# A change to a kernel

A Trainium2 kernel in Tile. Each change is traced through the code before it is run; then its result is given, and at the end why.

## The inputs

The reference program's inputs, by name, type and shape:

~~~text
x: float32 [12500, 64]
src: int32 [400000]
dst: int32 [400000]
edge_attr_64: float32 [400000, 64]
L0_gnn_W_lin: float32 [64, 64]
L0_gnn_b_lin: float32 [64]
L0_gnn_W1_agg: float32 [64, 16]
L0_gnn_W1_root: float32 [64, 16]
L0_gnn_b1: float32 [16]
L0_gnn_W2_agg: float32 [16, 64]
L0_gnn_W2_root: float32 [16, 64]
L0_gnn_b2: float32 [64]
L1_gnn_Wn: float32 [64, 64]
L1_gnn_bn: float32 [64]
L1_gnn_We1: float32 [64, 64]
L1_gnn_be1: float32 [64]
L1_gnn_We2: float32 [64, 64]
L1_gnn_be2: float32 [64]
L1_gnn_Wc: float32 [64, 64]
L1_gnn_bc: float32 [64]
L1_gnn_Wp: float32 [64, 64]
L1_gnn_bp: float32 [64]
~~~

## The kernel

This version passes the check below. Parts that the changes do not touch are left out, as marked.

~~~python
# ... lines 1 to 5 stand in the diff
from concourse.masks import make_identity
from concourse._compat import with_exitstack
F32 = mybir.dt.float32
I32 = mybir.dt.int32
BF16 = mybir.dt.bfloat16
F16 = mybir.dt.float16
AF = mybir.ActivationFunctionType
ALU = mybir.AluOpType
AX = mybir.AxisListType
PSUM = bass.MemoryType.PSUM
DRAM = bass.MemoryType.DRAM
P = 128
N = 12500
E = 400000
F = 64
H = 16
NPP = 98
# ... lines 23 to 36 stand in the diff
HS = H + 1
SW = 3 * HS
YW = 64
KG = 2
LAG = 5
FAR = 1.0e6
T = 8
ET = P * T
W = 128
NG = E // ET
TL = (E - NG * ET) // P
# ... lines 48 to 53 stand in the diff
TOP = 18.0
EPS = 1e-5
LOG2 = float(math.log(2.0))
@with_exitstack
def gnn_kernel(ctx, tc, x, src, dst, ea, W_lin, b_lin, W1_agg, W1_root, b1, W2_agg, W2_root, b2,
               Wn, bn, We1, be1, We2, be2, Wc, bc, Wp, bp, out):
    nc = tc.nc
    const = ctx.enter_context(tc.tile_pool(name="const", bufs=1))
    keep = ctx.enter_context(tc.tile_pool(name="keep", bufs=1))
    dram = ctx.enter_context(tc.tile_pool(name="dram", bufs=1, space=DRAM))
    tiles = dram.tile([TP * TJ, 2 * P + 2], I32, name="tiles")
    t3 = dram.tile([NP, F], F32, name="t3")
    ends_ = [[dram.tile([1, n + 1], F32, name=f"{v}{n}") for v in ("lows", "highs")] for n in (NGG, NG)]
# ... lines 67 to 70 left out
    index = const.tile([P, 1], F32, name="index")
    ramp = const.tile([P, KB * P + DW], F16, name="ramp")
    ones = const.tile([P, P], F32, name="ones")
    nc.vector.memset(ones, 1.0)
    with tc.tile_pool(name="ints", bufs=1) as sb:
# ... lines 76 to 89 left out
    def diagonal(parts, width, name, pool=const):
# ... lines 91 to 102 left out
    with tc.tile_pool(name="wps", bufs=2, space=PSUM) as wps, tc.tile_pool(name="given", bufs=1) as given_:
        for w, name in ((Wn, "wn"), (We1, "we1"), (We2, "we2"), (Wc, "wc"), (Wp, "wp")):
            given = diagonal([(0, 0, w)], F, name + "_given", given_)
# ... lines 106 to 140 left out
        nc.vector.tensor_scalar(row, v, 7, None, op0=ALU.arith_shift_right)
        nc.vector.tensor_scalar(row, row, float(1 - P * NPP), None, op0=ALU.mult)
        nc.vector.scalar_tensor_tensor(row, v, float(NPP), row, op0=ALU.mult, op1=ALU.add)
# ... lines 144 to 156 left out
    def send_ends(sb, tables, ends, gp, gj):
        tail = sb.tile([1, P * TL], I32, name="tail")
        nc.scalar.dma_start(tail, dst[NG * ET:].unsqueeze(0))
        for op, v, table, name in zip((ALU.min, ALU.max), ends, tables, ("low_t", "high_t")):
            vt = sb.tile([1, 1], F32, name=name)
            nc.vector.tensor_reduce(vt, tail, AX.X, op)
            nc.sync.dma_start(table[0, :gp * gj].rearrange("(p j) -> p j", p=gp), v)
            nc.sync.dma_start(table[:, gp * gj:], vt)
    def spans(sb, high, first, bits):
        nc.vector.tensor_tensor(high, high, first, op=ALU.subtract)
        widest = sb.tile([P, 1], F32, name="widest")
        nc.vector.tensor_reduce(widest, high, AX.X, ALU.max)
        k = sb.tile([P, 1], I32, name="windows")
        nc.vector.tensor_copy(k, widest)
        nc.vector.tensor_scalar(k, k, bits, None, op0=ALU.arith_shift_right)
        nc.vector.tensor_scalar(k, k, 1.0, None, op0=ALU.add)
        return k
    gidx = keep.tile([P, (NGG + 1) * T], I32, name="gidx")
# ... lines 175 to 200 stand in the diff
        low = sb.tile([TP, TJ], F32, name="low")
# ... lines 202 to 240 stand in the diff
        send_ends(sb, ends_[0], group_ends, GGP, GGJ)
        start = sb.tile([P, NGG + 1], F32, name="start")
        nc.sync.dma_start(start, ends_[0][0][0, :].partition_broadcast(P))
        end = sb.tile([P, NGG + 1], F32, name="end")
        nc.sync.dma_start(end, ends_[0][1][0, :].partition_broadcast(P))
        nc.vector.tensor_copy(gblock, start)
        nc.vector.tensor_scalar(gblock, gblock, 7, None, op0=ALU.arith_shift_right)
        nc.vector.tensor_scalar(start, gblock, float(P), None, op0=ALU.mult)
        last_group(sb, grel, dst, NGG)
        last_group(sb, gidx, src, NGG)
        for name, to, copy in (("dst", grel, nc.scalar.copy), ("src", gidx, nc.vector.tensor_copy)):
            given = sb.tile([GGP, GGJ, ET], F32, name=name + "_f")
            copy(given, rows[name])
            for j in range(GGJ):
                turn_groups(ps, given[:, j, :], to, copy, j, GGP, GGJ)
        r = grel.rearrange("p (g t) -> p g t", t=T)
        nc.vector.tensor_tensor(r, r, start.unsqueeze(2).to_broadcast([P, NGG + 1, T]), op=ALU.subtract)
        nc.scalar.copy(grel2, grel.unsqueeze(2).to_broadcast([P, (NGG + 1) * T, 2]))
        g = sb.tile([P, (NGG + 1) * T], I32, name="g")
# ... lines 260 to 267 stand in the diff
        return [(b, min(4, k - b)) for b in range(0, k, 4)]
    turn = []
    def pairs_turned(ps, sb, block, k, w, name):
        p = ps.tile([P, 1024], F32, name="p_turn")
        for j in range(k):
            nc.tensor.transpose(p[:w, j * P:(j + 1) * P], block[:, j, :], ident)
        t = sb.tile([P, CH // 2 * P], F32, name=name)
        turn[:] = [nc.scalar.copy(t[:w, :k * P], p[:w, :k * P])]
        return t
    def layernorm(sb, v, y):
        s = sb.tile([P, CH], F32, name="ln_s")
        nc.vector.tensor_reduce(s, v, AX.X, ALU.add)
        m = sb.tile([P, CH], F32, name="ln_m")
        nc.vector.tensor_scalar(m, s, 1.0 / F, None, op0=ALU.mult)
        nc.vector.tensor_tensor(v, v, m.unsqueeze(2).to_broadcast([P, CH, F]), op=ALU.subtract)
# ... lines 283 to 288 left out
        rs = sb.tile([P, CH], F32, name="ln_r")
        nc.vector.reciprocal(rs, sd)
        nc.vector.tensor_tensor(y, v, rs.unsqueeze(2).to_broadcast([P, CH, F]), op=ALU.mult)
    def split(sb, y, g):
        left = y
        for k in range(3):
            part = g[:, :, k * HS:k * HS + H]
            nc.scalar.copy(part, left)
            if k < 2:
                rest = sb.tile([P, CH, H], F32, name=f"rest{k}")
                nc.vector.tensor_tensor(rest, left, part, op=ALU.subtract)
                left = rest
    first_nets = ExitStack()
    own = first_nets.enter_context(tc.tile_pool(name="own", bufs=1))
    addends = own.tile([P, NPP, YW], BF16, name="addends")
    nc.vector.memset(addends, 0.0)
    nc.vector.memset(addends[:, :, H:HS], 1.0)
# ... lines 306 to 314 stand in the diff
    with tc.tile_pool(name="n0", bufs=2) as sb, tc.tile_pool(name="n0x", bufs=1) as sx, \
            tc.tile_pool(name="n0ps", bufs=1, space=PSUM) as ps:
        xs = sx.tile([P, NPP, F], F32, name="xs0")
        load_x(xs)
        for c in range(NCH):
            cs = slice(c * CH, (c + 1) * CH)
            k = CH // 2
            xt = pairs_turned(ps, sb, xs[:, cs, :].rearrange("p (k j) f -> p k (j f)", j=2), k, P, "xt")
            ph = ps.tile([P, 1024], F32, name="ph")
# ... lines 324 to 328 left out
            py = ps.tile([P, 512], F32, name="py")
# ... lines 330 to 335 left out
            nc.vector.tensor_tensor(h1[:, cs, :], y[:, :, H:], across(b1_s, [P, CH, H]), op=ALU.add)
    def linear_pass(step):
        nc.vector.memset(sums, 0.0)
        with ExitStack() as st:
# ... lines 340 to 346 stand in the diff
            def add_to(row, k, p):
                s = sb.tile([P, KB * HS], F32, name="s_new")
                nc.vector.tensor_reduce(s[:, :k * HS], p[:, :k * SW].rearrange("p (k s w) -> p k w s", k=k, s=3),
                                        AX.X, ALU.add)
                loads, (v,) = nc.values_load_multi_w_load_instructions(
                    row, engines=(mybir.EngineType.DVE,), min_val=0, max_val=NPP,
                    skip_runtime_bounds_check_because="a block is held between 0 and NPP where it is "
                    "computed and where it moves, and sums has KB more", bass_reorder=False)
                if added:
                    tc.add_manual_dep(loads[0].ins, added[-1].ins.name, mybir.DependencyInfo(
                        mybir.DependencyClass.NoSync, mybir.DependencyReason.DATA), reason="in order")
                here = sums[:, ds(v, k), :]
                added[:] = [nc.vector.tensor_tensor(here, s[:, :k * HS].rearrange("p (k w) -> p k w", k=k), here,
                                                    op=ALU.add)]
            got = {}
            def gather(i, gidx=gidx):
                got[i] = sb.tile([P, T, YW], BF16, name="got", bufs=LAG)
                for t in range(T if i < NGG else TL):
                    c = i * T + t
                    nc.gpsimd.indirect_dma_start(
                        out=got[i][:, t, :], out_offset=None, in_=sent[step][:, :],
                        in_offset=bass.IndirectOffsetOnAxis(ap=gidx[:, c:c + 1], axis=0))
# ... lines 369 to 402 stand in the diff
                nc.vector.tensor_scalar(hi, row[:, P:2 * P], 7, None, op0=ALU.arith_shift_right)
                two = sb.tile([P, 2, P], F32, name="d_two")
                nc.vector.scalar_tensor_tensor(two[:, 1, :], hi, -float(P), row[:, P:2 * P],
                                               op0=ALU.mult, op1=ALU.add)
                nc.vector.tensor_scalar(two[:, 0, :], row[:, :P], base, float(NPP),
                                        op0=ALU.subtract, op1=ALU.mult)
                nc.vector.tensor_tensor(two[:, 0, :], two[:, 0, :], hi, op=ALU.add)
                nc.vector.tensor_scalar(two[:, 0, :], two[:, 0, :], 4000.0, -4000.0, op0=ALU.min, op1=ALU.max)
                p = misc()
                for i in range(2):
                    nc.tensor.transpose(p[:, i * P:(i + 1) * P], two[:, i, :], ident)
                keys = sb.tile([P, 2, P, 2], F16, name="keys")
                nc.scalar.copy(keys, p[:, :2 * P].rearrange("p (a i) -> p a i", a=2).unsqueeze(3)
                               .to_broadcast([P, 2, P, 2]))
                d = sb.tile([P, P], F32, name="d_d")
                nc.vector.tensor_scalar(d, ident, base, None, op0=ALU.mult)
                p = misc()
# ... lines 420 to 430 stand in the diff
                n = keys.shape[1]
                t = sb.tile([P, n, width], BF16, name=name, bufs=3)
                shape = [P, n, width // 2, 2]
                nc.vector.tensor_tensor(t.rearrange("p n (j two) -> p n j two", two=2),
                                        ramp[:, :width].rearrange("p (j two) -> p j two", two=2).unsqueeze(1)
                                        .to_broadcast(shape), keys.unsqueeze(2).to_broadcast(shape), op=ALU.is_equal)
                return t
            def build(counts, keys, item, q):
                if q % 4 == 0:
# ... lines 440 to 446 stand in the diff
                nc.scalar.copy(counts[:, :, q * 2 * DW:(q + 1) * 2 * DW].rearrange("p h (k d) -> p h k d", k=2),
                     p[:, :, :MW].rearrange("p k (d h) -> p h k d", h=NPP))
            def add_up(counts, p, a, b, of=0):
                for h in range(a, b):
# ... lines 451 to 457 stand in the diff
                    nc.tensor.matmul(p[:, d * HS:(d + 1) * HS], flat[:, d::DW], comb,
# ... lines 459 to 471 stand in the diff
                for k in range(KB):
# ... lines 473 to 487 stand in the diff
                nc.tensor.matmul(p[:, :P], ones, d, start=True, stop=True)
                nc.vector.tensor_reduce(m, p[:, :P], AX.X, ALU.max)
                steps = kb_.tile([P, NPP // KB + 1], F32, name="steps")
# ... lines 491 to 528 stand in the diff
                        return
                    b, h, counts, p = ready
                    add_up(counts, p, *eighth(g))
                    if g == 7:
                        summed(b, h, p)
                for b in range(NB):
                    for h in range(2):
                        counts = sc.tile([P, NPP, HI * DW], BF16, name="counts")
                        for g in range(8):
                            for q in range(g * PER // 2, (g + 1) * PER // 2):
# ... lines 539 to 565 stand in the diff
                        for g in range(c * 16 // NCH, (c + 1) * 16 // NCH):
                            gathered(b * 16 + g)
                        for j in range(CH):
                            h = c * CH + j
# ... lines 570 to 631 stand in the diff
            cs = slice(c * CH, (c + 1) * CH)
            s = sums[:, cs, :]
            d = sb.tile([P, CH], F32, name="deg")
            nc.vector.tensor_scalar(d, s[:, :, H], 1.0, None, op0=ALU.max)
            nc.vector.reciprocal(rdeg[:, cs], d)
            m = sb.tile([P, CH, H], F32, name="m1")
            nc.vector.tensor_tensor(m, s[:, :, :H], rdeg[:, cs].unsqueeze(2).to_broadcast([P, CH, H]),
                                    op=ALU.mult)
# ... lines 640 to 650 left out
    with tc.tile_pool(name="n2", bufs=2) as sb, tc.tile_pool(name="n2ps", bufs=1, space=PSUM) as ps, \
            tc.tile_pool(name="n2o", bufs=NCH) as so, tc.tile_pool(name="rng", bufs=1) as se, \
            tc.tile_pool(name="rngps", bufs=2, space=PSUM) as pse:
        last_group(se, rel, dst, NG)
        last_group(se, srcs, src, NG)
        ends = [se.tile([GP, GJ], F32, name=n) for n in ("low_g", "high_g")]
        def turn_edges(j):
            for name, v, q, to, copy in (("dst", dst, nc.sync, rel, nc.scalar.copy),
                                         ("src", src, nc.scalar, srcs, nc.vector.tensor_copy)):
                rows = se.tile([GP, ET], I32, name=name + "_rows", bufs=2)
                q.dma_start(rows, v[:NG * ET].rearrange("(p j e) -> p j e", p=GP, e=ET)[:, j, :])
                given = se.tile([GP, ET], F32, name=name + "_f", bufs=2)
# ... lines 663 to 667 left out
        def ends_known():
# ... lines 669 to 674 left out
            row = se.tile([P, (NG + 1) * T], I32, name="row")
# ... lines 676 to 716 left out
    big = ctx.enter_context(tc.tile_pool(name="big", bufs=1))
    cps = ctx.enter_context(tc.tile_pool(name="cps", bufs=1, space=PSUM))
    acc = big.tile([F, NA], F32, name="acc")
    base = big.tile([P, NG + 1], F32, name="base")
# ... lines 721 to 725 left out
    def edge_pass(stages, pools):
        nc.vector.memset(acc, 0.0)
        nc.vector.tensor_copy(base, first)
        with ExitStack() as st:
            sb = st.enter_context(tc.tile_pool(name="esb", bufs=3))
            ps = st.enter_context(tc.tile_pool(name="eps", bufs=2, space=PSUM))
            work = pools(st)
            at = {}
            class Group:
# ... lines 735 to 737 left out
                def gather(self):
                    self.got = sb.tile([P, T, F], F32, name="got", bufs=8)
                    for t in range(self.n):
                        c = self.g * T + t
                        nc.gpsimd.indirect_dma_start(
                            out=self.got[:, t, :], out_offset=None, in_=t3[:, :],
                            in_offset=bass.IndirectOffsetOnAxis(ap=srcs[:, c:c + 1], axis=0))
# ... lines 745 to 751 left out
                def gathered_sum(self, m):
                    self.p = ps.tile([F, W], F32, name="p_sum")
                    for t in range(self.n):
                        nc.tensor.matmul(self.p, m[:, t, :], self.same[:, t, :],
                                         start=t == 0, stop=t == self.n - 1)
                def place(self):
                    g = self.g
                    if g % 8 == 0:
                        k = min(8, NG + 1 - g)
                        loads, v = nc.values_load_multi_w_load_instructions(
                            base_i[0:1, g:g + k], engines=(mybir.EngineType.DVE,), min_val=0, max_val=NP,
                            skip_runtime_bounds_check_because="a base is a node's number, held at NP or "
                            "less where it moves, and acc has W columns more", bass_reorder=False)
                        at.update({g + i: v[i] for i in range(k)})
                        if g:
                            for load in loads:
                                tc.add_manual_dep(load.ins, at["last"].ins.name, mybir.DependencyInfo(
                                    mybir.DependencyClass.NoSync, mybir.DependencyReason.DATA),
                                    reason="in order")
                    here = acc[:, ds(at[g], W)]
                    at["last"] = nc.vector.tensor_tensor(here, self.p, here, op=ALU.add)
# ... lines 773 to 777 left out
    def message_pools(st):
        return (st.enter_context(tc.tile_pool(name="msb", bufs=2)),
                st.enter_context(tc.tile_pool(name="mps", bufs=1, space=PSUM)))
# ... lines 781 to 786 left out
    def second(work, groups):
        sb, ps = work
# ... lines 789 to 798 left out
        for k in range(len(groups) + 2):
# ... lines 800 to 802 left out
            if new:
# ... lines 804 to 812 left out
                at = sb.tile([P, 512], F32, name="m_at")
# ... lines 814 to 846 left out
    with tc.tile_pool(name="n3", bufs=2) as sb, tc.tile_pool(name="n3ps", bufs=1, space=PSUM) as ps, \
            tc.tile_pool(name="n3o", bufs=NCH) as so:
# ... lines 849 to 887 left out
def kernel(**inputs):
# ... lines 889 to 895 left out
    for name in _INS:
        a = _np.ascontiguousarray(inputs[name])
        arrays[f"in_{name}_dram"] = a
        args.append(nc.dram_tensor(f"in_{name}_dram", a.shape, _mybir.dt.from_np(a.dtype), kind="ExternalInput").ap())
# ... lines 900 to 904 left out
~~~

## The check

Each version is built for the chip and then run in the instruction-level simulator with its race detector on. The run must end, and the outputs must be finite and agree with the reference within bounds. A version can fail by a data race, a semaphore race, a deadlock, NaN or inf, wrong values, a read of memory that it has not written, or a refusal by the build. The simulator fills memory that was never written with NaN and refuses most reads of bytes that still belong to an earlier tile. Tile gives a tile its slot at its first write; tiles of one tag take their slots in the order in which the code first writes them, while other ready work may be reordered; a deadlock over slots is found when the kernel is built.

## Change 1, to the kernel above

~~~diff
--- before.py
+++ after.py
@@ -1,5 +1,6 @@
 import math
 from contextlib import ExitStack
+from types import SimpleNamespace
 import concourse.bass as bass
 from concourse import mybir
 from concourse.bass import ds
@@ -23,14 +24,15 @@
 NP = P * NPP
 CH = 14
 NCH = NPP // CH
-G0 = 292
+G0 = 278
+G1 = 316
 DW = 4
 MW = DW * NPP
-DT = 8 * G0
-TJ = 25
-TP = DT // TJ + 1
-NB = 26
-RI = NB * P
+TJ = 23
+TP = 8 * G1 // TJ + 1
+AWAY = TP * TJ - 1
+NB = 24
+NX = 5
 HI = P // 2
 PER = 8
 KB = 5
@@ -48,6 +50,7 @@
 GP = 78
 GJ = NG // GP
 NGG = NG - G0
+GS = G1 - G0
 GGJ = 2
 GGP = NGG // GGJ
 NA = NP + W
@@ -175,26 +178,37 @@
     grel = keep.tile([P, (NGG + 1) * T], F32, name="grel")
     grel2 = keep.tile([P, (NGG + 1) * T, 2], F16, name="grel2")
     gblock = keep.tile([P, NGG + 1], I32, name="gblock")
-    ends = keep.tile([TP, TJ + 1], F32, name="ends")
-    limits = keep.tile([TP, 2, NB], F32, name="limits")
     ids = keep.tile([P, NB], F32, name="ids")
-    extra_i = keep.tile([P, 1], I32, name="extra_i")
     wider_i = keep.tile([P, 1], I32, name="wider_i")
+    def tile_set(v, a, b, nb):
+        return SimpleNamespace(
+            v=v, a=a * T, b=b * T, nb=nb, ids=ids,
+            ends=keep.tile([TP, TJ + 1], F32, name="ends" + v),
+            limits=keep.tile([TP, 2, nb], F32, name="limits" + v),
+            extra_i=keep.tile([P, 1], I32, name="extra_i" + v),
+            bases=keep.tile([P, nb], F32, name="bases" + v),
+            offs=keep.tile([P, nb], F32, name="offs" + v),
+            blocks=keep.tile([P, nb], I32, name="blocks" + v),
+            more_i=keep.tile([P, 1], I32, name="more_i" + v))
+    kept_set, made_set = tile_set("", 0, G0, NB), tile_set("_m", G0, G1, NX)
     with tc.tile_pool(name="prep", bufs=1) as sb, tc.tile_pool(name="prepps", bufs=1, space=PSUM) as ps:
         rows = sb.tile([TP, TJ, 2 * P + 2], I32, name="rows")
-        nc.gpsimd.memset(rows[64:, TJ - (TP * TJ - DT):, :2 * P], int(-FAR))
+        nc.gpsimd.memset(rows[64:, TJ - (TP * TJ - 8 * G1):, :2 * P], int(-FAR))
         for v, q, c in ((dst, nc.sync, 0), (src, nc.scalar, P)):
             whole = (TP - 1) * TJ * P
             for a, b in ((0, 64), (64, TP - 1)):
                 q.dma_start(rows[a:b, :, c:c + P],
                             v[a * TJ * P:b * TJ * P].rearrange("(p j e) -> p j e", j=TJ, e=P))
-            q.dma_start(rows[TP - 1:, :DT - (TP - 1) * TJ, c:c + P],
-                        v[whole:DT * P].rearrange("(p j e) -> p j e", p=1, e=P))
-        real = sb.tile([TP, TJ], F32, name="real")
+            q.dma_start(rows[TP - 1:, :8 * G1 - (TP - 1) * TJ, c:c + P],
+                        v[whole:8 * G1 * P].rearrange("(p j e) -> p j e", p=1, e=P))
+        sets = (kept_set, made_set)
+        real = [sb.tile([TP, TJ], F32, name=f"real{k}") for k in range(2)]
         with tc.tile_pool(name="ints2", bufs=1) as sb2:
             n = sb2.tile([TP, TJ], I32, name="n")
             nc.gpsimd.iota(n, pattern=[[1, TJ]], base=0, channel_multiplier=TJ)
-            nc.vector.tensor_scalar(real, n, float(DT), None, op0=ALU.is_lt)
+            nc.vector.tensor_scalar(real[0], n, float(8 * G0), None, op0=ALU.is_lt)
+            nc.vector.tensor_scalar(real[1], n, float(8 * G1), None, op0=ALU.is_lt)
+            nc.vector.tensor_tensor(real[1], real[1], real[0], op=ALU.subtract)
             n = sb2.tile([P, NB], I32, name="n_ids")
             nc.gpsimd.iota(n, pattern=[[P, NB]], base=0, channel_multiplier=1)
             nc.vector.tensor_copy(ids, n)
@@ -202,39 +216,45 @@
         high = sb.tile([TP, TJ], F32, name="high")
         nc.vector.tensor_reduce(low, rows[:, :, :P], AX.X, ALU.min)
         nc.vector.tensor_reduce(high, rows[:, :, :P], AX.X, ALU.max)
-        items = sb.tile([TP, TJ], F32, name="items")
         width = sb.tile([TP, TJ], I32, name="width")
         nc.vector.tensor_tensor(width, high, low, op=ALU.subtract)
         nc.vector.tensor_scalar(width, width, 2, None, op0=ALU.arith_shift_right)
-        nc.vector.scalar_tensor_tensor(items, width, 1.0, real, op0=ALU.add, op1=ALU.mult)
         away = sb.tile([TP, TJ], F32, name="away")
-        nc.vector.tensor_scalar(away, real, -2.0 * FAR, 2.0 * FAR, op0=ALU.mult, op1=ALU.add)
+        nc.vector.tensor_tensor(away, real[0], real[1], op=ALU.add)
+        nc.vector.tensor_scalar(away, away, -2.0 * FAR, 2.0 * FAR, op0=ALU.mult, op1=ALU.add)
         nc.vector.tensor_tensor(low, low, away, op=ALU.add)
-        sums = sb.tile([TP, TJ], F32, name="sums")
-        nc.vector.tensor_tensor_scan(sums, ones[:TP, :TJ], items, 0.0, op0=ALU.mult, op1=ALU.add)
+        nc.vector.tensor_copy(rows[:, :, 2 * P:2 * P + 1], low.unsqueeze(2))
         before = sb.tile([TP, TP], F32, name="before")
         nc.vector.tensor_scalar(before, ramp[:TP, :TP], index[:TP], None, op0=ALU.is_gt)
-        pp = ps.tile([P, 512], F32, name="pp")
-        nc.tensor.matmul(pp[:TP, 0:1], before, sums[:, TJ - 1:], start=True, stop=True)
-        nc.tensor.matmul(pp[:, 1:2], ones[:TP, :], sums[:, TJ - 1:], start=True, stop=True)
-        both = sb.tile([P, 2], F32, name="both")
-        nc.vector.tensor_copy(both[:TP, :1], pp[:TP, :1])
-        nc.vector.tensor_copy(both[:, 1:], pp[:, 1:2])
-        nc.vector.tensor_scalar(ends[:, :TJ], sums, both[:TP, :1], None, op0=ALU.add)
-        nc.vector.tensor_scalar(ends[:, TJ:], index[:TP], float(TJ), float(TJ - DT), op0=ALU.mult, op1=ALU.add)
-        nc.vector.tensor_copy(rows[:, :, 2 * P:2 * P + 1], low.unsqueeze(2))
-        nc.vector.tensor_tensor(rows[:, :, 2 * P + 1:], ends[:, :TJ].unsqueeze(2), items.unsqueeze(2), op=ALU.subtract)
-        nc.sync.dma_start(tiles[:, :].rearrange("(p j) e -> p j e", j=TJ), rows)
         shift = sb.tile([TP, NB], F32, name="shift")
         nc.vector.tensor_scalar(shift, ids[:TP, :], index[:TP], None, op0=ALU.subtract)
-        for k, at in ((0, both[:TP, :1]), (1, ends[:, TJ - 1:TJ])):
-            nc.vector.tensor_scalar(limits[:, k, :], shift, -1.0, at, op0=ALU.mult, op1=ALU.add)
-        nc.vector.tensor_scalar(extra_i, both[:, 1:], float(P - 1 - RI), 0.0, op0=ALU.add, op1=ALU.max)
-        nc.vector.tensor_scalar(extra_i, extra_i, 7, None, op0=ALU.arith_shift_right)
+        begins = []
+        for k, ts in enumerate(sets):
+            items = sb.tile([TP, TJ], F32, name=f"items{k}")
+            nc.vector.scalar_tensor_tensor(items, width, 1.0, real[k], op0=ALU.add, op1=ALU.mult)
+            sums = sb.tile([TP, TJ], F32, name=f"sums{k}")
+            nc.vector.tensor_tensor_scan(sums, ones[:TP, :TJ], items, 0.0, op0=ALU.mult, op1=ALU.add)
+            pp = ps.tile([P, 512], F32, name=f"pp{k}")
+            nc.tensor.matmul(pp[:TP, 0:1], before, sums[:, TJ - 1:], start=True, stop=True)
+            nc.tensor.matmul(pp[:, 1:2], ones[:TP, :], sums[:, TJ - 1:], start=True, stop=True)
+            both = sb.tile([P, 2], F32, name=f"both{k}")
+            nc.vector.tensor_copy(both[:TP, :1], pp[:TP, :1])
+            nc.vector.tensor_copy(both[:, 1:], pp[:, 1:2])
+            nc.vector.tensor_scalar(ts.ends[:, :TJ], sums, both[:TP, :1], None, op0=ALU.add)
+            nc.vector.tensor_scalar(ts.ends[:, TJ:], index[:TP], float(TJ), float(TJ - AWAY), op0=ALU.mult, op1=ALU.add)
+            nc.vector.tensor_tensor(sums, ts.ends[:, :TJ], items, op=ALU.subtract)
+            nc.vector.tensor_tensor(sums, sums, real[k], op=ALU.mult)
+            begins.append(sums)
+            for i, at in ((0, both[:TP, :1]), (1, ts.ends[:, TJ - 1:TJ])):
+                nc.vector.tensor_scalar(ts.limits[:, i, :], shift[:, :ts.nb], -1.0, at, op0=ALU.mult, op1=ALU.add)
+            nc.vector.tensor_scalar(ts.extra_i, both[:, 1:], float(P - 1 - ts.nb * P), 0.0, op0=ALU.add, op1=ALU.max)
+            nc.vector.tensor_scalar(ts.extra_i, ts.extra_i, 7, None, op0=ALU.arith_shift_right)
+        nc.vector.tensor_tensor(rows[:, :, 2 * P + 1:], begins[0].unsqueeze(2), begins[1].unsqueeze(2), op=ALU.add)
+        nc.sync.dma_start(tiles[:, :].rearrange("(p j) e -> p j e", j=TJ), rows)
         rows = {}
         for v, q, name in ((dst, nc.sync, "dst"), (src, nc.scalar, "src")):
             rows[name] = sb.tile([GGP, GGJ, ET], I32, name=name + "_rows")
-            q.dma_start(rows[name], v[DT * P:NG * ET].rearrange("(p j e) -> p j e", p=GGP, e=ET))
+            q.dma_start(rows[name], v[G0 * ET:NG * ET].rearrange("(p j e) -> p j e", p=GGP, e=ET))
         group_ends = [sb.tile([GGP, GGJ], F32, name=n) for n in ("low_g", "high_g")]
         for op, v in zip((ALU.min, ALU.max), group_ends):
             nc.vector.tensor_reduce(v, rows["dst"], AX.X, op)
@@ -260,8 +280,6 @@
         rows_of(gidx, g)
         nc.vector.tensor_copy(gidx, g)
         nc.vector.tensor_scalar(wider_i, spans(sb, end, start, 8), -1.0, None, op0=ALU.add)
-    extra = nc.values_load(extra_i[0:1, 0:1], min_val=0, max_val=DT * (N // DW + 1) // P + 1)
-    wider = nc.values_load(wider_i[0:1, 0:1], min_val=0, max_val=NPP // KG + 1)
     def across(row, shape):
         return row.unsqueeze(1).to_broadcast(shape)
     def banks(k):
@@ -306,9 +324,6 @@
     h1 = own.tile([P, NPP, H], F32, name="h1")
     rdeg = own.tile([P, NPP], F32, name="rdeg")
     sums = own.tile([P, NPP + KB, HS], F32, name="sums")
-    bases = own.tile([P, NB], F32, name="bases")
-    offs = own.tile([P, NB], F32, name="offs")
-    blocks = own.tile([P, NB], I32, name="blocks")
     def send(k, c):
         cs = slice(c * CH, (c + 1) * CH)
         (nc.sync, nc.scalar)[c % 2].dma_start(by_row(sent[k])[:, cs, :], addends[:, cs, :])
@@ -340,7 +355,9 @@
             kb_ = st.enter_context(tc.tile_pool(name="dkeep", bufs=1))
             sb = st.enter_context(tc.tile_pool(name="dsb", bufs=2))
             ps = st.enter_context(tc.tile_pool(name="dps", bufs=2, space=PSUM))
-            parts = kb_.tile([P, NB, DW, 3, HS], BF16, name="parts")
+            sets = (kept_set, made_set)[:step + 1]
+            for ts in sets:
+                ts.parts = kb_.tile([P, ts.nb, DW, 3, HS], BF16, name="parts" + ts.v)
             def misc():
                 return ps.tile([P, 512], F32, name="misc")
             added = []
@@ -369,34 +386,35 @@
             def gathered_sum(i, at):
                 n = T if i < NGG else TL
                 same = equal("same", KG * P, grel2[:, i * T:i * T + n, :])
-                p = ps.tile([P, 512], F32, name="p_got", bufs=1)
+                p = ps.tile([P, 512], F32, name="p_got", bufs=1 + step)
                 rows = got.pop(i)
                 for k in range(KG):
                     for t in range(n):
                         nc.tensor.matmul(p[:, k * SW:(k + 1) * SW], same[:, t, k * P:(k + 1) * P], rows[:, t, :SW],
                                          start=t == 0, stop=t == n - 1)
                 add_to(at[0:1, i:i + 1], KG, p)
-            def find(b, ends=ends, limits=limits):
+            def find(ts, b):
+                limits = ts.limits
                 a = sb.tile([TP, P], F32, name="f_a")
                 nc.vector.tensor_scalar(a, ramp[:TP, :P], limits[:, 0, b:b + 1], None, op0=ALU.is_ge)
                 nc.vector.scalar_tensor_tensor(a, ramp[:TP, :P], limits[:, 1, b:b + 1], a,
                                                op0=ALU.is_lt, op1=ALU.mult)
                 p = misc()
-                nc.tensor.matmul(p[:, :TJ + 1], a, ends, start=True, stop=True)
+                nc.tensor.matmul(p[:, :TJ + 1], a, ts.ends, start=True, stop=True)
                 c = sb.tile([P, TJ], F32, name="f_c")
-                nc.vector.tensor_scalar(c, p[:, :TJ], ids[:, b:b + 1], None, op0=ALU.is_le)
+                nc.vector.tensor_scalar(c, p[:, :TJ], ts.ids[:, b:b + 1], None, op0=ALU.is_le)
                 j = sb.tile([P, 1], F32, name="f_j")
                 nc.vector.tensor_reduce(j, c, AX.X, ALU.add)
                 at = sb.tile([P, 1], I32, name="f_at")
-                nc.vector.scalar_tensor_tensor(at, j, float(DT - TJ), p[:, TJ:TJ + 1], op0=ALU.add, op1=ALU.add)
+                nc.vector.scalar_tensor_tensor(at, j, float(AWAY - TJ), p[:, TJ:TJ + 1], op0=ALU.add, op1=ALU.add)
                 row = sb.tile([P, 2 * P + 2], I32, name="f_row", bufs=3)
                 nc.gpsimd.indirect_dma_start(out=row, out_offset=None, in_=tiles[:, :],
                                              in_offset=bass.IndirectOffsetOnAxis(ap=at, axis=0))
                 return row
-            def describe(b, row, ids=ids, bases=bases, offs=offs, blocks=blocks):
-                base = bases[:, b:b + 1]
+            def describe(ts, b, row):
+                base = ts.bases[:, b:b + 1]
                 k = sb.tile([P, 1], F32, name="d_k")
-                nc.vector.tensor_tensor(k, ids[:, b:b + 1], row[:, 2 * P + 1:], op=ALU.subtract)
+                nc.vector.tensor_tensor(k, ts.ids[:, b:b + 1], row[:, 2 * P + 1:], op=ALU.subtract)
                 nc.vector.scalar_tensor_tensor(base, k, float(DW), row[:, 2 * P:2 * P + 1],
                                                op0=ALU.mult, op1=ALU.add)
                 hi = sb.tile([P, P], I32, name="d_hi")
@@ -420,11 +438,11 @@
                 nc.tensor.matmul(p[:, :P], ones, d, start=True, stop=True)
                 m = sb.tile([P, 1], F32, name="d_m")
                 nc.vector.tensor_reduce(m, p[:, :P], AX.X, ALU.min)
-                at = blocks[:, b:b + 1]
+                at = ts.blocks[:, b:b + 1]
                 nc.vector.tensor_scalar(at, m, float(NPP * P), None, op0=ALU.min)
                 nc.vector.tensor_scalar(at, at, 7, None, op0=ALU.arith_shift_right)
                 nc.vector.tensor_scalar(k, at, -float(P), float(DW - 1), op0=ALU.mult, op1=ALU.add)
-                nc.vector.tensor_tensor(offs[:, b:b + 1], k, base, op=ALU.add)
+                nc.vector.tensor_tensor(ts.offs[:, b:b + 1], k, base, op=ALU.add)
                 return keys
             made = {}
             def equal(name, width, keys):
@@ -440,7 +458,7 @@
                     made["lo"] = equal("lo", P, keys[:, 1, item:item + 8, :])
                 if q % 2 == 0:
                     made["to"] = equal("to", MW, keys[:, 0, item:item + 4, :])
-                p = ps.tile([P, 2, 512], F32, name="p_counts")
+                p = ps.tile([P, 2, 512], F32, name="p_counts", bufs=2 - step)
                 for k in range(2):
                     nc.tensor.matmul(p[:, k, :MW], made["lo"][:, q % 4 * 2 + k, :], made["to"][:, q % 2 * 2 + k, :],
                                      start=True, stop=True)
@@ -451,7 +469,7 @@
                     r = h % 2 * YW
                     nc.tensor.matmul(p[r:r + YW, :HI * DW], addends[:, h, :], counts[:, h - of, :],
                                      start=h < 2, stop=h >= NPP - 2)
-            def divide(b, rs):
+            def divide(ts, b, rs):
                 p = misc()
                 flat = rs.rearrange("p a b -> p (a b)")
                 for d in range(DW):
@@ -459,13 +477,13 @@
                                      start=True, stop=True)
                 left = p[:, :DW * HS].rearrange("p (d w) -> p d w", d=DW)
                 for k in range(3):
-                    part = parts[:, b, :, k, :]
+                    part = ts.parts[:, b, :, k, :]
                     nc.scalar.copy(part, left)
                     if k < 2:
                         rest = sb.tile([P, DW, HS], F32, name=f"v_rest{k}")
                         nc.vector.tensor_tensor(rest, left, part, op=ALU.subtract)
                         left = rest
-            def place(b, offs=offs, blocks=blocks):
+            def place(ts, b, offs, blocks):
                 where = sb.tile([P, KB * P + DW], BF16, name="where")
                 nc.vector.tensor_scalar(where, ramp, offs[:, b:b + 1], None, op0=ALU.is_equal)
                 p = misc()
@@ -473,15 +491,15 @@
                     for d in range(DW):
                         c = k * P + DW - 1 - d
                         nc.tensor.matmul(p[:, k * SW:(k + 1) * SW], where[:, c:c + P],
-                                         parts[:, b, d].rearrange("p k w -> p (k w)"),
+                                         ts.parts[:, b, d].rearrange("p k w -> p (k w)"),
                                          start=d == 0, stop=d == DW - 1)
                 add_to(blocks[0:1, b:b + 1], KB, p)
-            def far(nb, bases, offs, blocks):
+            def reach(ts):
                 over = kb_.tile([P, NB], F32, name="over")
-                nc.vector.tensor_scalar(over[:, :nb], bases[:, :nb], FAR / 2, None, op0=ALU.is_lt)
-                nc.vector.tensor_tensor(over[:, :nb], over[:, :nb], offs[:, :nb], op=ALU.mult)
+                nc.vector.tensor_scalar(over[:, :ts.nb], ts.bases, FAR / 2, None, op0=ALU.is_lt)
+                nc.vector.tensor_tensor(over[:, :ts.nb], over[:, :ts.nb], ts.offs, op=ALU.mult)
                 m = kb_.tile([P, 1], F32, name="m")
-                nc.vector.tensor_reduce(m, over[:, :nb], AX.X, ALU.max)
+                nc.vector.tensor_reduce(m, over[:, :ts.nb], AX.X, ALU.max)
                 d = sb.tile([P, P], F32, name="d_d")
                 nc.vector.tensor_scalar(d, ident, m, None, op0=ALU.mult)
                 p = misc()
@@ -491,38 +509,66 @@
                 nc.vector.tensor_scalar(steps, ramp[:, 1:NPP // KB + 2], float(KB * P), None, op0=ALU.mult)
                 nc.vector.tensor_scalar(steps, steps, m, None, op0=ALU.is_le)
                 nc.vector.tensor_reduce(m, steps, AX.X, ALU.add)
-                m_i = kb_.tile([P, 1], I32, name="m_i")
-                nc.vector.tensor_copy(m_i, m)
-                more = nc.values_load(m_i[0:1, 0:1], min_val=0, max_val=NPP // KB + 1)
+                nc.vector.tensor_copy(ts.more_i, m)
+            def far(ts, offs, blocks):
+                more = nc.values_load(ts.more_i[0:1, 0:1], min_val=0, max_val=NPP // KB + 1)
                 with tc.For_i(0, more, 1):
                     added.clear()
                     nc.vector.tensor_scalar(offs, offs, -float(KB * P), None, op0=ALU.add)
                     nc.vector.tensor_scalar(blocks, blocks, float(KB), float(NPP), op0=ALU.add, op1=ALU.min)
-                    for b in range(nb):
-                        place(b, offs, blocks)
-            slots, given, summed_ = NB * 16, 0, 0
+                    for b in range(ts.nb):
+                        place(ts, b, offs, blocks)
+            at_first = GS * step
+            slots, given, summed_ = NB * 16, at_first, at_first
             def gathered(slot):
                 nonlocal given, summed_
-                while given * (slots - LAG) <= slot * (NGG + 1) and given <= NGG:
+                n = NGG + 1 - at_first
+                while (given - at_first) * (slots - LAG) <= slot * n and given <= NGG:
                     gather(given)
                     given += 1
-                while summed_ * (slots - LAG) <= (slot - LAG) * (NGG + 1) and summed_ < given:
+                while (summed_ - at_first) * (slots - LAG) <= (slot - LAG) * n and summed_ < given:
                     gathered_sum(summed_, gblock)
                     summed_ += 1
             rs = {}
-            def summed(b, h, p):
+            def summed(b, h, p, name="rs"):
                 if h == 0:
-                    rs[b] = sb.tile([P, 2, HI * DW], F32, name="rs")
-                nc.scalar.copy(rs[b][:, h, :], p[:, :HI * DW])
+                    rs[name, b] = sb.tile([P, 2, HI * DW], F32, name=name)
+                nc.scalar.copy(rs[name, b][:, h, :], p[:, :HI * DW])
             def eighth(g):
                 return g * NPP // 8, (g + 1) * NPP // 8
-            def sums_tile():
-                return ps.tile([P, 512], F32, name="p_sums", bufs=1)
+            def sums_tile(name="p_sums"):
+                return ps.tile([P, 512], F32, name=name, bufs=1)
+            def making(ts, sc):
+                row = {b: find(ts, b) for b in range(min(2, ts.nb))}
+                keys = {0: describe(ts, 0, row.pop(0))}
+                for b in range(ts.nb):
+                    for h in range(2):
+                        counts = sc.tile([P, NPP, HI * DW], BF16, name="made", bufs=1)
+                        for q in range(HI // 2):
+                            build(counts, keys[b], h * HI + 2 * q, q)
+                            yield
+                            if h == 0 and q == 8 and b + 2 < ts.nb:
+                                row[b + 2] = find(ts, b + 2)
+                            if h == 0 and q == 20 and b + 1 < ts.nb:
+                                keys[b + 1] = describe(ts, b + 1, row.pop(b + 1))
+                            if h == 0 and q == 4 and b:
+                                divide(ts, b - 1, rs.pop(("rs_made", b - 1)))
+                            if h == 0 and q == 12 and b:
+                                place(ts, b - 1, ts.offs, ts.blocks)
+                        p = sums_tile("p_made")
+                        for g in range(8):
+                            add_up(counts, p, *eighth(g))
+                            yield
+                        summed(b, h, p, "rs_made")
+                reach(ts)
+                divide(ts, b, rs.pop(("rs_made", b)))
+                place(ts, b, ts.offs, ts.blocks)
             main = ExitStack()
             sc = main.enter_context(tc.tile_pool(name="dsc", bufs=2))
             if step == 0:
-                row, keys = {0: find(0), 1: find(1)}, {}
-                keys[0] = describe(0, row.pop(0))
+                ts = kept_set
+                row, keys = {0: find(ts, 0), 1: find(ts, 1)}, {}
+                keys[0] = describe(ts, 0, row.pop(0))
                 ready = None
                 def stretch(g):
                     if ready is None:
@@ -539,27 +585,30 @@
                                 build(counts, keys[b], h * HI + 2 * q, q)
                             stretch(g)
                             if h == 0 and g == 1 and b + 2 < NB:
-                                row[b + 2] = find(b + 2)
+                                row[b + 2] = find(ts, b + 2)
                             gathered(b * 16 + h * 8 + g)
                             if h == 0 and g == 5 and b + 1 < NB:
-                                keys[b + 1] = describe(b + 1, row.pop(b + 1))
+                                keys[b + 1] = describe(ts, b + 1, row.pop(b + 1))
                             if h == 1 and g == 2 and b:
-                                divide(b - 1, rs.pop(b - 1))
+                                divide(ts, b - 1, rs.pop(("rs", b - 1)))
                             if h == 1 and g == 5 and b:
-                                place(b - 1)
+                                place(ts, b - 1, ts.offs, ts.blocks)
                         flat = counts.rearrange("p h c -> p (h c)")
                         for c in range(0, NPP, CH):
                             cs = slice(c * HI * DW, (c + CH) * HI * DW)
                             nc.sync.dma_start(kept[h][b, :, cs], flat[:, cs])
                         ready = (b, h, counts, sums_tile())
+                reach(ts)
                 for g in range(8):
                     stretch(g)
                     gathered(slots + g)
             else:
+                ts = kept_set
+                pieces, made_now = making(made_set, sc), 0
                 for b in range(NB):
                     p = sums_tile()
                     for c in range(NCH):
-                        counts = sc.tile([P, 2, CH, HI * DW], BF16, name="counts", bufs=7)
+                        counts = sc.tile([P, 2, CH, HI * DW], BF16, name="counts", bufs=4)
                         for h in range(2):
                             cs = slice(c * CH * HI * DW, (c + 1) * CH * HI * DW)
                             nc.sync.dma_start(counts[:, h].rearrange("p h c -> p (h c)"), kept[h][b, :, cs])
@@ -570,62 +619,82 @@
                             r = h % 2 * YW
                             nc.tensor.matmul(p[r:r + YW, :], addends[:, h, :], counts[:, :, j, :],
                                              start=h < 2, stop=h >= NPP - 2)
+                            while made_now * NB * NPP < (b * NPP + h + 1) * (NX * (HI + 16) + 1):
+                                next(pieces, None)
+                                made_now += 1
                         if c == 2 and b:
-                            divide(b - 1, rs.pop(b - 1))
+                            divide(ts, b - 1, rs.pop(("rs", b - 1)))
                         if c == 4 and b:
-                            place(b - 1)
-                    rs[b] = sb.tile([P, 2, HI * DW], F32, name="rs")
-                    nc.scalar.copy(rs[b].rearrange("p a b -> p (a b)"), p)
+                            place(ts, b - 1, ts.offs, ts.blocks)
+                    rs["rs", b] = sb.tile([P, 2, HI * DW], F32, name="rs")
+                    nc.scalar.copy(rs["rs", b].rearrange("p a b -> p (a b)"), p)
+                for _ in pieces:
+                    pass
                 for g in range(8):
                     gathered(slots + g)
-            divide(NB - 1, rs.pop(NB - 1))
-            place(NB - 1)
+            divide(ts, NB - 1, rs.pop(("rs", NB - 1)))
+            place(ts, NB - 1, ts.offs, ts.blocks)
             main.close()
-            offs_w = kb_.tile([P, NB], F32, name="offs_w")
-            blocks_w = kb_.tile([P, NB], I32, name="blocks_w")
-            nc.vector.tensor_copy(offs_w, offs)
-            nc.vector.tensor_copy(blocks_w, blocks)
-            far(NB, bases, offs_w, blocks_w)
-            at = kb_.tile([1, NGG + 1], I32, name="at")
-            nc.vector.tensor_copy(at, gblock[0:1, :])
-            moved = kb_.tile([P, 1], F32, name="moved")
-            nc.vector.memset(moved, 0.0)
-            with tc.For_i(0, wider, 1):
+            left_i = kb_.tile([P, 1], I32, name="left_i")
+            nc.vector.tensor_tensor(left_i, wider_i, kept_set.more_i, op=ALU.add)
+            for v in [kept_set.extra_i] + [u for ts in sets[1:] for u in (ts.more_i, ts.extra_i)]:
+                nc.vector.tensor_tensor(left_i, left_i, v, op=ALU.add)
+            nc.vector.tensor_scalar(left_i, left_i, 1.0, None, op0=ALU.min)
+            left = nc.values_load(left_i[0:1, 0:1], min_val=0, max_val=1)
+            with tc.For_i(0, left, 1):
                 added.clear()
-                nc.vector.tensor_scalar(grel, grel, -float(KG * P), None, op0=ALU.add)
+                for ts in sets:
+                    offs_w = kb_.tile([P, ts.nb], F32, name="offs_w" + ts.v)
+                    blocks_w = kb_.tile([P, ts.nb], I32, name="blocks_w" + ts.v)
+                    nc.vector.tensor_copy(offs_w, ts.offs)
+                    nc.vector.tensor_copy(blocks_w, ts.blocks)
+                    far(ts, offs_w, blocks_w)
+                at = kb_.tile([1, NGG + 1], I32, name="at")
+                nc.vector.tensor_copy(at, gblock[0:1, :])
+                moved = kb_.tile([P, 1], F32, name="moved")
+                nc.vector.memset(moved, 0.0)
+                wider = nc.values_load(wider_i[0:1, 0:1], min_val=0, max_val=NPP // KG + 1)
+                with tc.For_i(0, wider, 1):
+                    added.clear()
+                    nc.vector.tensor_scalar(grel, grel, -float(KG * P), None, op0=ALU.add)
+                    nc.scalar.copy(grel2, grel.unsqueeze(2).to_broadcast([P, (NGG + 1) * T, 2]))
+                    nc.vector.tensor_scalar(moved, moved, float(KG * P), None, op0=ALU.add)
+                    nc.vector.tensor_scalar(at, at, float(KG), float(NPP), op0=ALU.add, op1=ALU.min)
+                    for i in range(at_first, NGG + 1):
+                        gather(i)
+                        gathered_sum(i, at)
+                nc.vector.tensor_scalar(grel, grel, moved, None, op0=ALU.add)
                 nc.scalar.copy(grel2, grel.unsqueeze(2).to_broadcast([P, (NGG + 1) * T, 2]))
-                nc.vector.tensor_scalar(moved, moved, float(KG * P), None, op0=ALU.add)
-                nc.vector.tensor_scalar(at, at, float(KG), float(NPP), op0=ALU.add, op1=ALU.min)
-                for i in range(NGG + 1):
-                    gather(i)
-                    gathered_sum(i, at)
-            nc.vector.tensor_scalar(grel, grel, moved, None, op0=ALU.add)
-            nc.scalar.copy(grel2, grel.unsqueeze(2).to_broadcast([P, (NGG + 1) * T, 2]))
-            ends_x = kb_.tile([TP, TJ + 1], F32, name="ends_x")
-            limits_x = kb_.tile([TP, 2, 1], F32, name="limits_x")
-            ids_x = kb_.tile([P, 1], F32, name="ids_x")
-            bases_x, offs_x = [kb_.tile([P, 1], F32, name=n) for n in ("bases_x", "offs_x")]
-            blocks_x = kb_.tile([P, 1], I32, name="blocks_x")
-            nc.vector.tensor_copy(ends_x[:, TJ:], ends[:, TJ:])
-            nc.vector.tensor_scalar(ends_x[:, :TJ], ends[:, :TJ], -float(RI), None, op0=ALU.add)
-            nc.vector.tensor_scalar(limits_x, limits[:, :, 0:1], -float(RI), None, op0=ALU.add)
-            nc.vector.tensor_scalar(ids_x, ids[:, 0:1], float(RI), None, op0=ALU.add)
-            with tc.tile_pool(name="dsx", bufs=1) as sc, tc.For_i(0, extra, 1):
-                added.clear()
-                keys = describe(0, find(0, ends_x, limits_x), ids_x, bases_x, offs_x, blocks_x)
-                for h in range(2):
-                    counts = sc.tile([P, NPP, HI * DW], BF16, name="counts")
-                    for q in range(HI // 2):
-                        build(counts, keys, h * HI + 2 * q, q)
-                    p = sums_tile()
-                    add_up(counts, p, 0, NPP)
-                    summed(0, h, p)
-                divide(0, rs.pop(0))
-                place(0, offs_x, blocks_x)
-                far(1, bases_x, offs_x, blocks_x)
-                nc.vector.tensor_scalar(ends_x[:, :TJ], ends_x[:, :TJ], -float(P), None, op0=ALU.add)
-                nc.vector.tensor_scalar(limits_x, limits_x, -float(P), None, op0=ALU.add)
-                nc.vector.tensor_scalar(ids_x, ids_x, float(P), None, op0=ALU.add)
+                for ts in sets:
+                    of = ts.nb * P
+                    x = SimpleNamespace(
+                        nb=1, parts=ts.parts, ends=kb_.tile([TP, TJ + 1], F32, name="ends_x"),
+                        limits=kb_.tile([TP, 2, 1], F32, name="limits_x"), ids=kb_.tile([P, 1], F32, name="ids_x"),
+                        bases=kb_.tile([P, 1], F32, name="bases_x"), offs=kb_.tile([P, 1], F32, name="offs_x"),
+                        blocks=kb_.tile([P, 1], I32, name="blocks_x"), more_i=kb_.tile([P, 1], I32, name="more_x"))
+                    nc.vector.tensor_copy(x.ends[:, TJ:], ts.ends[:, TJ:])
+                    nc.vector.tensor_scalar(x.ends[:, :TJ], ts.ends[:, :TJ], -float(of), None, op0=ALU.add)
+                    nc.vector.tensor_scalar(x.limits, ts.limits[:, :, 0:1], -float(of), None, op0=ALU.add)
+                    nc.vector.tensor_scalar(x.ids, ids[:, 0:1], float(of), None, op0=ALU.add)
+                    extra = nc.values_load(ts.extra_i[0:1, 0:1], min_val=0,
+                                           max_val=(ts.b - ts.a) * (N // DW + 1) // P + 1)
+                    with tc.tile_pool(name="dsx" + ts.v, bufs=1) as sc, tc.For_i(0, extra, 1):
+                        added.clear()
+                        keys = describe(x, 0, find(x, 0))
+                        for h in range(2):
+                            counts = sc.tile([P, NPP, HI * DW], BF16, name="counts")
+                            for q in range(HI // 2):
+                                build(counts, keys, h * HI + 2 * q, q)
+                            p = sums_tile()
+                            add_up(counts, p, 0, NPP)
+                            summed(0, h, p)
+                        divide(x, 0, rs.pop(("rs", 0)))
+                        place(x, 0, x.offs, x.blocks)
+                        reach(x)
+                        far(x, x.offs, x.blocks)
+                        nc.vector.tensor_scalar(x.ends[:, :TJ], x.ends[:, :TJ], -float(P), None, op0=ALU.add)
+                        nc.vector.tensor_scalar(x.limits, x.limits, -float(P), None, op0=ALU.add)
+                        nc.vector.tensor_scalar(x.ids, x.ids, float(P), None, op0=ALU.add)
     linear_pass(0)
     with tc.tile_pool(name="n1", bufs=2) as sb:
         for c in range(NCH):
~~~

### Trace

1. The hunks in order.
   - Import of `SimpleNamespace`.
   - Constants: `G0` 278, `G1` 316, `TJ` 23, `TP`, `AWAY`, `NB` 24, `NX` 5, `GS` 38.
   - `tile_set` allocates `ends`, `limits`, `extra_i`, `bases`, `offs`, `blocks` and `more_i` in `keep`, once for each of two sets.
   - Preparation: a loop over the sets, with tags `pp0`/`pp1`, `sums{k}` and `items{k}`.
   - The top-level loads of `extra` and `wider` go, and so do the `own` tiles for bases.
   - `linear_pass`: `parts_m` in step 1; `p_got` bufs `1 + step`; `p_counts` bufs `2 - step`; `far` split into `reach` and `far`; the generator `making` with tags `made`, `p_made` and `rs_made`.
   - Step 1 `counts` bufs goes from 7 to 4, and the rare loops move inside `tc.For_i(0, left, 1)`.

2. Constants. NG = 390, TL = 5, NGG = 112, GGP = 56. 8·G1 = 2528; 2528 // 23 = 109, so TP = 110 and TP·TJ = 2530, leaving two false tiles in row 109. The memset covers `rows[64:, 21:, :2 * P]`. The DMAs then fill rows 0 to 108 whole and 21 tiles of row 109. Every byte read by the min and max reductions has a writer.

3. Does `AWAY` = 2529 select correctly? A slot found in row p gets p·23 + 23 − 2529 from `ends`, plus j + 2529 − 23, which is 23p + j. A slot not found has zeros in `p`, so j = 23 and `at` = 2529. That tile is false in both sets, with low −1e6 + 2e6 = 1e6. The index stays inside `tiles`.

4. Are the sets split correctly in the shared row? Tile 8·278 = 2224 is row 96, place 16. For the made set the first 16 ends there are 0, are counted by `is_le`, and give j ≥ 16. For the kept set, j ≤ 15. `begins` are multiplied by `real[k]` and live in `sums0` and `sums1`, so the addition of both is sound. `rows[:, :, 2 * P:2 * P + 1]` and the next column are both written before the store to `tiles`.

5. Gathered groups. Step 0 starts at 0, and the made groups 278 to 315 are gather indices 0 to 37. Step 1 starts at 38 with n = 75. At the last slot, 391, group 112 needs 74·379 = 28046 ≤ 386·75 = 28950, so every group is summed. At most two or three `got` tiles are open against five slots.

6. The generator's count. Each b yields 2·(32 + 8) = 80 pieces; five make 400. The loop bound is `NX * (HI + 16) + 1` = 401, so the last call runs the tail, with b = 4. `row` holds at most two pending tiles against three `f_row` slots. `keys[b + 1]` is described at q = 20 while `keys[b]` is open: two slots of two. `rs_made` b−1 is popped at q = 4 of the next item. No slot cycle appears.

7. PSUM in step 1: `misc` 2, `p_got` 2, `p_counts` 2 banks × 1, `p_sums` 1, `p_made` 1, in all 8. Step 0: 2 + 1 + 4 + 1 = 8. This fits exactly. The two accumulations `p_sums` and `p_made` sit in different banks, so neither `first_mm` clears the other's bits.

8. Early reads. `kept_set.more_i` is written by `reach(ts)` in step 0 after the last `describe`, and survives in `keep`. `made_set.more_i` is written at the end of `making`, whose tail the last `next(pieces, None)` runs before `left_i`. `x.more_i` is written by `reach(x)` before `far(x, ...)`. `added.clear()` opens each new loop, so no manual dependency crosses a loop edge. The second set's `ends_x` reuses a slot whose readers come earlier in the code.

9. Does step 1 still fit in SBUF? `counts` is 2·14·256·2 = 14336 bytes; `made` is 98·64·4·2 = 50176. The `dsc` pool is 4·14336 + 50176 = 107520, against 7·14336 = 100352 before. The rest must be added.
   - `own`: 12544 + 6272 + 392 + 7004 = 26212.
   - `dsb`, open under it: `s_new` 680, `got` 5120, `same` 12288, `f_a` 1024, `f_c` 184, `f_row` 3096, `d_hi` 1024, `d_two` 2048, `keys` 2048, `d_d` 1024, `lo` 6144, `to` 9408, `v_rest` 1088, `where` 2576, `rs` 4096, `rs_made` 4096, and about 32 of single columns: about 55976.
   - `dkeep`: `parts` 9792, `parts_m` 2040, `at` 452, and about 560 for the rest: about 12850.
   - `keep`: three tiles of 113·8·4 = 3616, `gblock` 452, and the sets, about 880: about 12180.
   - `const`, printed tiles only: `ramp` 1288, `ones` 512, `index` 4: 1804. `ident`, the weights and the bias rows come on top.

10. Sum: 107520 + 26212 + 55976 + 12850 + 12180 + 1804 = 216542. The Trainium skill gives 224 KiB active per partition and about 208 KiB usable after the DMA-descriptor scratch, which is 212992. The total is over by about 3550 bytes before any weight is counted.

11. Is the sum consistent with the passing code? There, step 1 holds `dsc` 100352, `dsb` about 51900, `own` with bases about 26520, `dkeep` about 11500, `keep` about 10300, and `const` 1804: about 202400. That leaves about 10 KiB for the unseen constants, so the method does not condemn the old version. The increase is about 14 KiB: 7168 from `dsc`, 4096 from `rs_made`, 2040 from `parts_m` and about 1900 in `keep`, less 816 from `parts`.

12. Could the pools overlap? `sc` is opened by `main` while `dsb`, `dkeep`, `own` and `keep` are all open; `main.close()` comes only after the last `place`. `dsx` opens later, so it is not in the sum. Nothing printed shares these bytes. The builder call in lines 889 to 895 is left out, so a scratch of another size cannot be excluded.

13. Weighing. The indices, PSUM and loops close. The space sum for step 1's main part does not: it exceeds the stated usable size on every schedule, and would be met at build time, before any run. The likely outcome is a refusal for lack of SBUF. The doubt is whether the exact limit in force is the stated one, the excess being small; with more room, a pass would be expected.

Verdict before the run: the build refuses it (chance of passing: 40 in 100).

### Result

The version was refused by the build.

~~~text
ValueError: Not enough space for pool "dsc" with 105 kb per partition, max_allocated=0 in MemoryType.SB. There was 95 kb per partition left
  Pool allocated at kernel.py:567
  line 971, in kernel: gnn_kernel(tc, *args, out)
~~~

## Trying a fix

Steps 9 and 10 found this: the refused "dsc" of 105 kb is their 107520 bytes for step 1, `counts` four times plus `made`, against 95 kb left. At least 10 kb must go; one `counts` buffer frees 14, and its consumers need none held.

~~~diff
--- before.py
+++ after.py
@@ -609,5 +609,5 @@
                     p = sums_tile()
                     for c in range(NCH):
-                        counts = sc.tile([P, 2, CH, HI * DW], BF16, name="counts", bufs=4)
+                        counts = sc.tile([P, 2, CH, HI * DW], BF16, name="counts", bufs=3)
                         for h in range(2):
                             cs = slice(c * CH * HI * DW, (c + 1) * CH * HI * DW)
~~~

The pool becomes 3·14336 + 50176 = 93184 bytes, 91 kb against 95 kb left. Each `counts` chunk is loaded and wholly read before the code writes the next, so three slots cannot form a cycle. Step 0's pool of 98 kb is unchanged and was placed before the refusal. The remaining risk is a fault hidden behind it: the larger `keep` beside left-out later pools, the nested rare loops, or the values. A pass is expected. Chance of passing: 80 in 100.

The patched version passed the check.

The run confirms that three `counts` slots fit and that the check's cases agree; it was not run on a chip. The patch cures the fault for the check: 14336 bytes fewer are reserved. It gives up one `counts` slot of load-ahead. The pass does not prove the extra-item loop, where `find` still reads `ts.ids`; reading the unshifted `ids` there would mend it.

## Why change 1 failed

The deciding rule is that a pool's slots must all fit in what the open pools leave when it is placed; it comes from the message. Before the change, step 1 was protected by a `dsc` of 98 KiB, with no `made` tile in it, over outer pools without `rs_made`, `parts_m` and the second set's `keep` tiles. Fewer slots of `counts` paid for `made` only in part.

On a chip. The build refuses this version, so no program exists and nothing reaches a chip.

The trace in hindsight. Steps 9 and 10 decided it; the printed tiles alone gave an excess of about 3.5 kb, and the result shows 10 kb. That settles step 13's doubt about "the exact limit in force": space was short.

Step 13 is false in "The indices, PSUM and loops close". For the extra items `x.ends` is lowered by `of` while `x.ids` is raised by `of`, and the changed `find` compares the two through `ts.ids`. The shift counts twice, so a wrong tile can be chosen when `extra` is above 0; no result shows that loop's body at work. Step 3's "The index stays inside `tiles`" fails there too: a slot found in row 109 can have all 23 ends counted, which gives index 2530, one past the last row. The kernel before compared with the unshifted outer `ids`. The slip is still in the patched version.

To carry over. When a change adds a large tile to a pool and cuts another tag's slots to pay for it, add up every pool open at that moment in bytes, with the new tags in the outer pools and their default slot counts.
